# A change to a kernel

A Trainium2 kernel in raw Bass. Each change is traced through the code before it is run; then its result is given, and at the end why.

## The inputs

The reference program's inputs, by name, type and shape:

~~~text
x: float32 [50000, 256]
src: int32 [25000]
dst: int32 [25000]
edge_attr_20: float32 [25000, 20]
L0_gnn_Wf1: float32 [20, 256]
L0_gnn_bf1: float32 [256]
L0_gnn_Wf2: float32 [256, 256]
L0_gnn_bf2: float32 [256]
L0_gnn_Wu1: float32 [256, 256]
L0_gnn_bu1: float32 [256]
L0_gnn_Wu2: float32 [256, 256]
L0_gnn_bu2: float32 [256]
L0_gnn_gamma: float32 [256]
L0_gnn_beta: float32 [256]
L1_gnn_theta_w: float32 [256, 256]
L1_gnn_theta_b: float32 [256]
L1_gnn_phi_w: float32 [256, 256]
L1_gnn_phi_b: float32 [256]
~~~

## The kernel

This version passes the check below. Parts that the changes do not touch are left out, as marked.

~~~python
from contextlib import ExitStack
import concourse.bass as bass
from concourse import mybir
F32 = mybir.dt.float32
BF16 = mybir.dt.bfloat16
I32 = mybir.dt.int32
U32 = mybir.dt.uint32
ALU = mybir.AluOpType
ACT = mybir.ActivationFunctionType
P = 128
SUB = 4
TE = SUB * P
LO = 256
ROUND = 1.5 * 2.0 ** 31
SKIP = 65536.0
EPS = 1e-5
class Tile:
    def __init__(self, c, unroll=1, k=None):
        self.c, self.unroll, self.k = c, unroll, k
        self.n = c if k is None else k * unroll + c
    def slot(self, m):
        return self.c % m
    def turn(self, m):
        return self.c // m if self.k is None else self.k * (self.unroll // m) + self.c // m
def pipeline(eng, count, unroll, stages):
    lags = max(lag for lag, _ in stages)
    def step(c, k=None):
        for lag, body in stages:
            if k is not None or 0 <= c - lag < count:
                body(Tile(c - lag, unroll, k))
    first = lags + max(unroll, 2)
    rounds = (count - first) // unroll
    for c in range(first):
        step(c)
    with eng.Fori(0, rounds) as k:
        for j in range(unroll):
            step(first + j, k)
    for c in range(first + rounds * unroll, count + lags):
        step(c)
def wait(eng, sem, value, most=None):
    if isinstance(value, int):
        if most is not None:
            value = min(value, most)
        if value <= 0:
            return
    eng.wait_ge(sem, value)
def build(nc, x, src, dst, attr, wf1, bf1, wf2, bf2, wu1, bu1, wu2, bu2, gamma, beta,
          theta_w, theta_b, phi_w, phi_b, out):
    N, D = x.shape
    E, G = attr.shape
    KC = D // P
    NT = -(-E // TE)
    COLS = NT * SUB
    EP = NT * TE
    PAD_KEY = N + 47
    assert N <= PAD_KEY < LO * LO and KC == 2 and D == LO
    W0 = 24
    OTHER0, KEY0 = G, G + 2
    W1 = 4
    OTHER1, KEY1 = 0, 2
    R = 10
    NN = N // (P * R)
    TAIL = N - NN * P * R
    assert TAIL <= P
    ctx = ExitStack()
    with ctx:
        def sb(name, shape, dt=F32):
            return ctx.enter_context(nc.sbuf_tensor(name, shape, dt))
        def ps(name, shape, dt=F32):
            return ctx.enter_context(nc.psum_tensor(name, shape, dt))
        def sem(name):
            return ctx.enter_context(nc.semaphore(name))
        sorted0 = nc.dram_tensor("sorted0", (EP + 1, W0), F32).ap()
        sorted1 = nc.dram_tensor("sorted1", (EP + 1, W1), F32).ap()
        d_tab = nc.dram_tensor("d_tab", (N, D), F32).ap()
        x1_tab = nc.dram_tensor("x1_tab", (N, D), F32).ap()
# ... lines 77 to 81 left out
        before = sb("before", [P, P])
        before_b = sb("before_b", [P, P], BF16)
        ones = sb("ones", [P, LO])
# ... lines 85 to 103 left out
        bn_sum = sb("bn_sum", [P, 2, D])
        key_i = sb("key_i", [P, 2, COLS], I32)
        other_i = sb("other_i", [P, 2, COLS], I32)
        part_i = sb("part_i", [P, 2, COLS], I32)
        part_f = sb("part_f", [P, NT, 2, SUB])
        high_b = sb("high_b", [P, COLS], BF16)
        pay1 = sb("pay1", [P, COLS, W1])
# ... lines 111 to 142 left out
        attr_s = h1_xt[:, 0:COLS * G].rearrange("p (t g) -> p t g", g=G)
# ... lines 144 to 147 left out
        sq = sb("sq", [P, 2, SUB, D])
        acc_d = sb("acc_d", [P, SUB, D])
        acc_q = sb("acc_q", [P, SUB, D])
        node_x_all = sb("node_x_all", [P, 2 * R * D])
        node_d_all = sb("node_d_all", [P, 2 * R * D])
        node_x = node_x_all[:, :].rearrange("p (s r d) -> p s r d", s=2, r=R)
        node_d = node_d_all[:, :].rearrange("p (s r d) -> p s r d", s=2, r=R)
        pay0 = node_x_all[:, 0:COLS * W0].rearrange("p (t w) -> p t w", w=W0)
        gathered2 = node_d_all[:, 0:4 * SUB * D].rearrange("p (s g d) -> p s g d", s=4, g=SUB)
        stats = sb("stats", [P, 2, R, 6])
        moment = sb("moment", [P, 2, 5, R])
        spread = sb("spread", [P, 2, 2, R])
        sd = sb("sd", [P, 2, 2, R])
        inv = sb("inv", [P, 2, 2, R])
        neg = sb("neg", [P, 2, 2, R])
        bank = [ps(f"bank{i}", [P, TE]) for i in range(8)]
        s_pad = sem("padding_set")
        s_const = sem("constants_made")
        s_const_v = sem("constants_cast")
        s_key_in = sem("keys_loaded")
        s_attr_in = sem("attributes_loaded")
        s_w_in = sem("weights_loaded")
        s_zero = sem("zeros_made")
        s_fill = sem("d_tab_filled")
# ... lines 172 to 175 left out
        s_z0 = sem("z0_ready")
        s_h0 = sem("h0_in_psum")
        s_h0_v = sem("h0_step")
        s_pay = sem("payload_step")
        def sort_sems(a):
            return {k: sem(f"{k}{a}") for k in (
                "split", "parts_c", "hot_c", "counted", "prefix", "offset", "base_in", "parts_s", "hot_s",
                "high_bank", "high_ready", "ready", "tab_hi_ready", "tab_ready", "added", "looked_up",
                "place_found", "place_ready", "pay_ready", "pay_all")} | {
                    "scattered": [sem(f"scattered{a}_{i}") for i in range(2)]}
        sort_s = [sort_sems(0), sort_sems(1)]
        def layer_sems(a, names):
            return {k: sem(f"{k}{a}") for k in names} | {
                "edges_in": [sem(f"edges_in{a}_{i}") for i in range(4)],
                "gathered": [sem(f"gathered{a}_{i}") for i in range(2)],
                "scattered": [sem(f"rows_scattered{a}_{i}") for i in range(2)]}
# ... lines 192 to 199 left out
        s_bn_sd = sem("batch_norm_sd")
        s_bn_v = sem("batch_norm_variance")
        nd = {k: sem(f"node_{k}") for k in ("step", "stats", "mv", "spread", "sd", "inv", "neg", "rows")}
        nd_in = [sem(f"node_in_{i}") for i in range(2)]
        nd_out = [sem(f"node_out_{i}") for i in range(2)]
        s_pad_row = sem("pad_rows_written")
        sorted_rows = [t[0:EP, :].rearrange("(t s p) w -> t p s w", s=SUB, p=P) for t in (sorted0, sorted1)]
        next_rows = [t[1:EP + 1, :].rearrange("(t s p) w -> t p s w", s=SUB, p=P) for t in (sorted0, sorted1)]
        def node_tiles(t):
            return t[0:NN * P * R, :].rearrange("(t p r) d -> t p r d", p=P, r=R)
        WT = [W0, W1]
        KEY = [KEY0, KEY1]
        OTHER = [OTHER0, OTHER1]
        FULL = E // COLS
        REST = E - FULL * COLS
        def halves(a):
            return part_i[:, a, :].rearrange("p (t s) -> p t s", s=SUB)
        block = ctx.enter_context(nc.Block())
        @block.sync
        def _(sp):
# ... lines 220 to 222 left out
                             arr[0:FULL * COLS].rearrange("(p t) -> p t", t=COLS)).then_inc(s_key_in, 16)
                sp.dma_start(tile[FULL:FULL + 1, slot, 0:REST],
                             arr[FULL * COLS:E].rearrange("(p t) -> p t", p=1)).then_inc(s_key_in, 16)
            sp.dma_start(attr_s[0:FULL, :, :],
                         attr[0:FULL * COLS, :].rearrange("(p t) g -> p t g", t=COLS)).then_inc(s_attr_in, 16)
            sp.dma_start(attr_s[FULL:FULL + 1, 0:REST, :],
                         attr[FULL * COLS:E, :].rearrange("(p t) g -> p t g", p=1)).then_inc(s_attr_in, 16)
# ... lines 230 to 238 left out
            sp.wait_ge(s_const, 8)
            sp.dma_start(sorted0[EP:EP + 1, :], pad_row[:, :]).then_inc(s_pad_row, 16)
            sp.dma_start(sorted1[EP:EP + 1, :], pad_row[:, 0:W1]).then_inc(s_pad_row, 16)
            sp.wait_ge(s_zero, 1)
            with sp.Fori(0, NN) as t:
                sp.dma_start(node_tiles(d_tab)[t], node_d[:, 0, :, :]).then_inc(s_fill, 16)
            sp.dma_start(d_tab[NN * P * R:N, :], node_d[0:TAIL, 0, 0, :]).then_inc(s_fill, 16)
            def load_edges(a, ly):
                def body(t):
                    s = t.slot(4)
                    wait(sp, ly["key_bank"], t.n - 3)
                    wait(sp, ly["tails"], t.n - 3)
                    if a == 0:
                        wait(sp, ly["attr_bank"], t.n - 3)
                    wait(sp, ly["ends"], t.n - 3)
                    if t.k is None and t.c == 0:
                        for i in range(2):
                            sp.wait_ge(sort_s[a]["scattered"][i], 16 * SUB * ((NT + 1 - i) // 2))
                        sp.wait_ge(s_pad_row, 32)
                    sp.dma_start(edge[:, s, :, 0:WT[a]], sorted_rows[a][t.n]).then_inc(ly["edges_in"][s], 16)
                    sp.dma_start(next_key[:, s, :], next_rows[a][t.n][:, :, KEY[a]],
                                 allow_slow_non_contiguous=True).then_inc(ly["edges_in"][s], 16)
                return body
            pipeline(sp, NT, 4, [(0, load_edges(0, l0))])
            def load_nodes(t):
                s = t.slot(2)
                wait(sp, nd_out[s], t.turn(2) * 32)
                sp.dma_start(node_x[:, s, :, :], node_tiles(x)[t.n]).then_inc(nd_in[s], 16)
                sp.dma_start(node_d[:, s, :, :], node_tiles(d_tab)[t.n]).then_inc(nd_in[s], 16)
            def store_nodes(t):
                s = t.slot(2)
                sp.wait_ge(nd["rows"], (t.n + 1) * 1)
                sp.dma_start(node_tiles(x1_tab)[t.n], node_d[:, s, :, :]).then_inc(nd_out[s], 16)
                sp.dma_start(node_tiles(out)[t.n], node_x[:, s, :, :]).then_inc(nd_out[s], 16)
            sp.wait_ge(s_fill, 16 * (NN + 1))
            for i in range(2):
                sp.wait_ge(l0["scattered"][i], 16 * SUB * ((NT + 1 - i) // 2))
            pipeline(sp, NN, 2, [(0, load_nodes), (1, store_nodes)])
            s = NN % 2
            sp.wait_ge(nd_out[s], (NN // 2) * 32)
            sp.dma_start(node_x[0:TAIL, s, 0, :], x[NN * P * R:N, :]).then_inc(nd_in[s], 16)
            sp.dma_start(node_d[0:TAIL, s, 0, :], d_tab[NN * P * R:N, :]).then_inc(nd_in[s], 16)
            sp.wait_ge(nd["rows"], NN + 1)
            sp.dma_start(x1_tab[NN * P * R:N, :], node_d[0:TAIL, s, 0, :]).then_inc(nd_out[s], 16)
            sp.dma_start(out[NN * P * R:N, :], node_x[0:TAIL, s, 0, :]).then_inc(nd_out[s], 16)
            pipeline(sp, NT, 4, [(0, load_edges(1, l1))])
        @block.gpsimd
        def _(pool):
# ... lines 287 to 299 left out
            def scatter_payload(a, so, table):
                def body(t):
                    s = t.slot(2)
                    pool.wait_ge(so["pay_ready"], t.n + 1)
                    pool.wait_ge(so["place_ready"], t.n + 1)
                    pool.nop(nofuse=True)
                    for g in range(SUB):
                        pool.indirect_dma_start(
                            out=table, out_offset=bass.IndirectOffsetOnAxis(
                                ap=place_i[:, s, g:g + 1].bitcast(U32), axis=0),
                            in_=pay_t[:, s, g, 0:WT[a]], in_offset=None).then_inc(so["scattered"][s], 16)
                return body
            def gather(idx, table, to, done):
                for g in range(SUB):
                    pool.indirect_dma_start(
                        out=to[:, g, :], out_offset=None, in_=table,
                        in_offset=bass.IndirectOffsetOnAxis(ap=idx[g], axis=0)).then_inc(done, 16)
            def scatter_tails(table, ready, rows, sems):
                def body(t):
                    s = t.slot(2)
                    pool.wait_ge(ready[0], ready[1] * (t.n + 1))
                    pool.nop(nofuse=True)
                    for g in range(SUB):
                        pool.indirect_dma_start(
                            out=table, out_offset=bass.IndirectOffsetOnAxis(
                                ap=tail_i[:, t.slot(4), g:g + 1].bitcast(U32), axis=0),
                            in_=rows[:, s, g, :], in_offset=None, bounds_check=N - 1,
                            oob_is_err=False).then_inc(sems[s], 16)
                return body
# ... lines 329 to 333 left out
                pool.nop(nofuse=True)
                gather([ends_i[:, t.slot(4), 0, g:g + 1].bitcast(U32) for g in range(SUB)], x,
                       gathered[:, s], l0["gathered"][s])
            pool.wait_ge(s_fill, 16 * (NN + 1))
            pipeline(pool, NT, 4, [(0, gather0), (3, scatter_tails(d_tab, (l0["d"], 2), d_rows, l0["scattered"]))])
            pipeline(pool, NT, 2, [(0, scatter_payload(1, sort_s[1], sorted1))])
            def gather1(t):
                s = t.slot(2)
                wait(pool, l1["xt_bank"], 2 * (t.n - 1))
                wait(pool, l1["sum"], 2 * (t.n - 3))
                pool.wait_ge(l1["ends"], t.n + 1)
                pool.nop(nofuse=True)
                q = t.slot(4)
                gather([ends_i[:, q, 0, g:g + 1].bitcast(U32) for g in range(SUB)], x1_tab,
                       gathered[:, s], l1["gathered"][s])
                gather([ends_i[:, q, 1, g:g + 1].bitcast(U32) for g in range(SUB)], x1_tab,
                       gathered2[:, q], l1["gathered"][s])
            for s in range(2):
                pool.wait_ge(nd_out[s], 32 * ((NN + 1 + 1 - s) // 2))
            pipeline(pool, NT, 4, [(0, gather1), (3, scatter_tails(out, (l1["rows"], 1), sq, l1["scattered"]))])
            for i in range(2):
                pool.wait_ge(l1["scattered"][i], 16 * SUB * ((NT + 1 - i) // 2))
# ... lines 356 to 359 left out
        def _(pe):
            def sort(a, so):
                pe.matmul(tab_bank[:, :], zeros_b[:, 0:P], zeros_b[:, :], start=True, stop=False, skip_group_check=True)
                def add_counts(s, last_sem):
                    for g in range(SUB):
                        for c in range(2):
                            mm = pe.matmul(tab_bank[:, c * LO:(c + 1) * LO], hot_hi[:, s, g, c * P:(c + 1) * P],
                                           hot_lo[:, s, g, :], start=False, stop=(g == SUB - 1 and c == 1),
                                           skip_group_check=True)
                    mm.then_inc(last_sem, 1)
                def count(t):
                    pe.wait_ge(so["hot_c"], t.n + 1)
                    add_counts(t.slot(2), so["counted"])
                pipeline(pe, NT, 2, [(0, count)])
                pe.wait_ge(so["prefix"], 4)
                pe.matmul(off_bank[:, 0:2], before[:, :], tot[:, :], start=True, stop=False, skip_group_check=True)
                pe.matmul(off_bank[:, 1:2], ones[:, 0:P], tot[:, 0:1], start=False, stop=True,
                          skip_group_check=True).then_inc(so["offset"], 1)
                pe.wait_ge(so["prefix"], 7)
                pe.matmul(tab_bank[:, 0:LO], ident[:, :], base[:, 0, :], start=True, stop=False, skip_group_check=True)
                pe.matmul(tab_bank[:, LO:2 * LO], ident[:, :], base[:, 1, :], start=False, stop=False,
                          skip_group_check=True).then_inc(so["base_in"], 1)
                def high_rows(t):
                    wait(pe, so["high_ready"], t.n - 1)
                    for g in range(SUB):
                        mm = pe.transpose(high_bank[t.slot(2)][:, g * P:(g + 1) * P],
                                          high_b[:, bass.ds(t.n * SUB + g, 1)].to_broadcast([P, P]), ident_b[:, :])
                    mm.then_inc(so["high_bank"], 1)
                def look_up(t):
                    s = t.slot(2)
                    pe.wait_ge(so["tab_ready"], t.n + 1)
                    pe.wait_ge(so["hot_s"], t.n + 1)
                    add_counts(s, so["added"])
                    pe.wait_ge(so["ready"], t.n + 1)
                    wait(pe, so["place_found"], t.n - 1)
                    for g in range(SUB):
                        to = bank[4 + 2 * s + g // 2][:, (g % 2) * LO:(g % 2 + 1) * LO]
                        for c in range(2):
                            hot = hot_hi_t[:, s, c, g * P:(g + 1) * P]
                            pe.matmul(to, hot, tab_hi[:, s, c * LO:(c + 1) * LO], start=(c == 0), stop=False)
                            pe.matmul(to, hot, tab_lo[:, s, c * LO:(c + 1) * LO], start=False, stop=False)
                        for e in range(g + 1):
                            mm = pe.matmul(to, earlier[:, s, e, g * P:(g + 1) * P], hot_lo[:, s, e, :],
                                           start=False, stop=(e == g))
                    mm.then_inc(so["looked_up"], 1)
                pipeline(pe, NT, 2, [(0, high_rows), (1, look_up)])
            pe.wait_ge(s_const, 8)
            pe.wait_ge(s_const_v, 5)
            pe.wait_ge(s_w_in, 16 * 14)
            pe.wait_ge(s_w2, 1)
            for j, w in enumerate((theta_n, phi_n)):
# ... lines 411 to 418 left out
            mm.then_inc(s_h0, 1)
            pe.wait_ge(s_wt_used, 4)
            pe.wait_ge(s_h0_v, 2)
            sort(0, sort_s[0])
            pe.wait_ge(sort_s[0]["place_found"], NT)
            L = l0
            def keys_attrs(t):
# ... lines 426 to 500 left out
                                   start=(g == 0), stop=(g == SUB - 1))
            mm.then_inc(s_sum, 1)
            pe.wait_ge(s_bn, 1)
            sort(1, sort_s[1])
            pe.wait_ge(sort_s[1]["place_found"], NT)
            M = l1
            def edge_rows(t):
                s = t.slot(2)
# ... lines 509 to 553 left out
        def _(act):
# ... lines 555 to 561 left out
                for c in range(KC):
                    act.copy(w[:, c, :], bank[1 + 2 * j + c][:, 0:D]).then_inc(s_wt_used, 1)
            act.wait_ge(s_attr_in, 32)
            act.copy(pay0[:, :, 0:G], attr_s[:, :, :]).then_inc(s_pay, 1)
            def sort(a, so, pay):
                def high_copy(t):
                    s = t.slot(2)
                    act.wait_ge(so["high_bank"], t.n + 1)
                    wait(act, so["ready"], t.n - 1)
                    act.copy(high_row[:, s, :], high_bank[s]).then_inc(so["high_ready"], 1)
                def lay_out(t):
                    s = t.slot(2)
                    wait(act, so["scattered"][s], 64 * t.turn(2))
                    act.copy(pay_t[:, s, :, 0:WT[a]],
                             pay[:, bass.ds(t.n * SUB, SUB), :]).then_inc(so["pay_ready"], 1)
                act.wait_ge(so["pay_all"], 3)
                pipeline(act, NT, 2, [(0, high_copy), (1, lay_out)])
            act.wait_ge(s_pay, 1)
            sort(0, sort_s[0], pay0)
            L = l0
            def keys_attrs(t):
                s = t.slot(2)
                wait(act, L["same"], t.n - 1)
                if not (t.k is None and t.c == 0):
                    act.wait_ge(L["key_row"], t.n)
                    act.copy(key_row[:, s, 0:1], key_row[:, 1 - s, TE:TE + 1])
                act.wait_ge(L["key_bank"], t.n + 1)
                act.copy(key_row[:, s, 1:TE + 1], bank[4][:, :]).then_inc(L["key_row"], 1)
                act.wait_ge(L["attr_bank"], t.n + 1)
                act.copy(attr_t[:, :], bank[5][0:G, :]).then_inc(L["attr_t"], 1)
# ... lines 592 to 619 left out
            act.wait_ge(s_bn_v, 1)
            act.activation(bn_tmp[:, :], bn_tmp[:, :], ACT.Sqrt).then_inc(s_bn_sd, 1)
            def roots(t, rows=P, r=R):
                s = t.slot(2)
                act.wait_ge(nd["spread"], t.n + 1)
                act.activation(sd[0:rows, s, :, 0:r], spread[0:rows, s, :, 0:r], ACT.Sqrt).then_inc(nd["sd"], 1)
            def norm_rows(t, rows=P, r=R):
                s = t.slot(2)
                act.wait_ge(nd["neg"], t.n + 1)
                for j in range(r):
                    act.activation(node_x[0:rows, s, j, :], node_d[0:rows, s, j, :], ACT.Identity,
                                   scale=inv[0:rows, s, 1, j:j + 1], bias=neg[0:rows, s, 1, j:j + 1])
                for j in range(r):
                    mm = act.activation(node_d[0:rows, s, j, :], node_d[0:rows, s, j, :], ACT.Identity,
                                        scale=inv[0:rows, s, 0, j:j + 1], bias=neg[0:rows, s, 0, j:j + 1])
                mm.then_inc(nd["rows"], 1)
            pipeline(act, NN, 2, [(0, roots), (0, norm_rows)])
            roots(Tile(NN), TAIL, 1)
            norm_rows(Tile(NN), TAIL, 1)
            sort(1, sort_s[1], pay1)
            M = l1
            def best_norm(t):
                s = t.slot(2)
                act.wait_ge(M["spread"], t.n + 1)
                act.activation(sd[:, s, 0, 0:SUB], spread[:, s, 0, 0:SUB], ACT.Sqrt).then_inc(M["sd"], 1)
                act.wait_ge(M["neg"], t.n + 1)
                wait(act, M["scattered"][s], 64 * t.turn(2))
                for g in range(SUB):
                    mm = act.activation(sq[:, s, g, :], d_rows[:, s, g, :], ACT.Identity,
                                        scale=inv[:, s, 0, g:g + 1], bias=neg[:, s, 0, g:g + 1])
                mm.then_inc(M["rows"], 1)
# ... lines 651 to 672 left out
        @block.vector
        def _(dve):
            dve.memset(key_i[:, :, :], PAD_KEY)
            dve.memset(attr_s[:, :, :], 0.0)
            dve.memset(other_i[:, :, :], 0).then_inc(s_pad, 1)
            dve.memset(node_d[:, 0, :, :], 0.0).then_inc(s_zero, 1)
            dve.memset(zeros_b[:, :], 0.0).then_inc(s_const_v, 1)
            dve.memset(acc_d[:, :, :], 0.0)
            dve.memset(acc_q[:, :, :], 0.0)
            dve.memset(pay0[:, :, G:W0], 0.0)
            dve.memset(key_row[:, 0, 0:1], -1.0).then_inc(s_prep, 1)
            dve.wait_ge(s_const, 8)
            dve.tensor_copy(iota_b[:, :], iota_f[:, :]).then_inc(s_const_v, 1)
            dve.tensor_copy(ident_b[:, :], ident[:, :]).then_inc(s_const_v, 1)
            dve.tensor_copy(before_b[:, :], before[:, :]).then_inc(s_const_v, 1)
            dve.wait_ge(s_key_in, 16 * 8)
            dve.memset(pay1[:, :, :], 0.0).then_inc(s_const_v, 1)
            dve.wait_ge(s_const_v, 5)
            dve.wait_ge(s_prep, 1)
            def split(a, so, pay, w):
                dve.tensor_scalar(part_i[:, 0, :], key_i[:, a, :], 8, None, ALU.logical_shift_right)
                dve.tensor_scalar(part_i[:, 1, :], key_i[:, a, :], LO - 1, None, ALU.bitwise_and).then_inc(so["split"], 1)
                dve.wait_ge(so["split"], 1)
                dve.tensor_copy(part_f[:, :, 0, :], halves(0))
                dve.tensor_copy(high_b[:, :], part_i[:, 0, :])
                dve.tensor_copy(part_f[:, :, 1, :], halves(1)).then_inc(so["split"], 1)
                dve.tensor_copy(pay[:, :, KEY[a]], key_i[:, a, :]).then_inc(so["pay_all"], 1)
                dve.tensor_copy(pay[:, :, OTHER[a]], other_i[:, a, :]).then_inc(so["pay_all"], 1)
                if a == 1:
                    dve.tensor_copy(pay[:, :, OTHER[a] + 1], other_i[:, 0, :]).then_inc(so["pay_all"], 1)
                else:
                    dve.tensor_copy(pay[:, :, W0 - 1], key_i[:, a, :]).then_inc(so["pay_all"], 1)
                dve.wait_ge(so["split"], 2)
            def one_hots(t, so, parts_sem, hot_sem):
                s = t.slot(2)
                dve.tensor_copy(parts[:, s, :, :], part_f[:, bass.ds(t.n, 1), :, :].rearrange(
                    "p a c s -> p (a c) s")).then_inc(so[parts_sem], 1)
                dve.wait_ge(so[parts_sem], t.n + 1)
                for g in range(SUB):
                    dve.tensor_scalar(hot_hi[:, s, g, :], iota_b[:, :], parts[:, s, 0, g:g + 1], None, ALU.is_equal)
                    mm = dve.tensor_scalar(hot_lo[:, s, g, :], iota_b[:, :], parts[:, s, 1, g:g + 1], None, ALU.is_equal)
                mm.then_inc(so[hot_sem], 1)
# ... lines 715 to 770 left out
                    wait(dve, so["scattered"][s], 64 * t.turn(2))
                    dve.tensor_copy(place_i[:, s, :], place_f[:, s, :]).then_inc(so["place_ready"], 1)
                pipeline(dve, NT, 2, [(1, read_table), (2, find_place), (0, prepare)])
            split(0, sort_s[0], pay0, W0)
            dve.wait_ge(s_w_in, 16 * 14)
            dve.tensor_tensor(phi_n[:, :, :], phi_n[:, :, :], theta_n[:, :, :], ALU.subtract).then_inc(s_w2, 1)
            dve.tensor_tensor(cols[:, 5, :], cols[:, 3, :], cols[:, 4, :], ALU.add)
# ... lines 778 to 802 left out
            L = l0
# ... lines 804 to 820 left out
                dve.tensor_tensor(acc_q[:, :, :], acc_q[:, :, :], sq[:, s, :, :], ALU.add).then_inc(L["stats"], 1)
            def keys0(t):
                tails(t, L, KEY0)
                compare_keys(t, L)
# ... lines 825 to 842 left out
            def bn(ins):
                steps[0] += 1
                ins.then_inc(s_bn, 1)
                dve.wait_ge(s_bn, steps[0])
# ... lines 847 to 854 left out
            bn(dve.tensor_tensor(bn_scale[:, :], bn_tmp[:, :], rows_b[:, 1, :], ALU.mult))
            bn(dve.tensor_tensor(bn_tmp[:, :], bn_sum[:, 0, :], bn_scale[:, :], ALU.mult))
            bn(dve.tensor_tensor(bn_shift[:, :], rows_b[:, 2, :], bn_tmp[:, :], ALU.subtract))
            def moments(sem_of, t, rows, r):
                s = t.slot(2)
                st = stats[0:rows, s, 0:r, :].rearrange("p r k -> p k r")
                mo = moment[0:rows, s, :, 0:r]
                dve.wait_ge(sem_of["stats"], t.n + 1)
                dve.tensor_tensor(mo[:, 0, :], st[:, 1, :], st[:, 4, :], ALU.add)
                dve.tensor_tensor(mo[:, 1, :], st[:, 1, :], st[:, 4, :], ALU.subtract)
                dve.tensor_tensor(mo[:, 2, :], st[:, 2, :], st[:, 5, :], ALU.add).then_inc(sem_of["mv"], 1)
                dve.wait_ge(sem_of["mv"], 3 * t.n + 1)
                dve.scalar_tensor_tensor(out=mo[:, 3, :], in0=mo[:, 1, :], scalar=0.25, in1=mo[:, 1, :],
                                         op0=ALU.mult, op1=ALU.mult).then_inc(sem_of["mv"], 1)
                dve.wait_ge(sem_of["mv"], 3 * t.n + 2)
                dve.scalar_tensor_tensor(out=mo[:, 4, :], in0=mo[:, 2, :], scalar=1.0 / D, in1=mo[:, 3, :],
                                         op0=ALU.mult, op1=ALU.add).then_inc(sem_of["mv"], 1)
                dve.wait_ge(sem_of["mv"], 3 * t.n + 3)
            def node(t, rows=P, r=R):
                s = t.slot(2)
                xr, dr = node_x[0:rows, s, 0:r, :], node_d[0:rows, s, 0:r, :]
                def wide(v):
                    return v[0:rows, :].rearrange("p (a d) -> p a d", a=1).to_broadcast([rows, r, D])
                dve.wait_ge(nd_in[s], 32 * t.turn(2) + 32)
                dve.tensor_tensor(dr, dr, wide(bn_scale), ALU.mult).then_inc(nd["step"], 1)
                dve.wait_ge(nd["step"], 3 * t.n + 1)
                dve.scalar_tensor_tensor(out=dr, in0=xr, scalar=2.0, in1=dr, op0=ALU.mult, op1=ALU.add).then_inc(nd["step"], 1)
                dve.wait_ge(nd["step"], 3 * t.n + 2)
                dve.tensor_tensor(dr, dr, wide(bn_shift), ALU.add).then_inc(nd["step"], 1)
                dve.wait_ge(nd["step"], 3 * t.n + 3)
                for j in range(r):
                    mm = dve.bn_stats(stats[0:rows, s, j, :], node_d[0:rows, s, j, :])
                mm.then_inc(nd["stats"], 1)
                moments(nd, t, rows, r)
                dve.tensor_scalar(spread[0:rows, s, 0, 0:r], moment[0:rows, s, 4, 0:r], EPS, None, ALU.add)
                dve.tensor_scalar(spread[0:rows, s, 1, 0:r], moment[0:rows, s, 4, 0:r], 1.0 + EPS, EPS * EPS,
                                  ALU.mult, ALU.add).then_inc(nd["spread"], 1)
            def node_scales(t, rows=P, r=R):
                s = t.slot(2)
                dve.wait_ge(nd["sd"], t.n + 1)
                dve.reciprocal(inv[0:rows, s, :, 0:r], sd[0:rows, s, :, 0:r]).then_inc(nd["inv"], 1)
                dve.wait_ge(nd["inv"], t.n + 1)
                for j in range(2):
                    mm = dve.scalar_tensor_tensor(out=neg[0:rows, s, j, 0:r], in0=moment[0:rows, s, 0, 0:r], scalar=-0.5,
                                                  in1=inv[0:rows, s, j, 0:r], op0=ALU.mult, op1=ALU.mult)
                mm.then_inc(nd["neg"], 1)
            pipeline(dve, NN, 2, [(0, node), (0, node_scales)])
            node(Tile(NN), TAIL, 1)
            node_scales(Tile(NN), TAIL, 1)
            split(1, sort_s[1], pay1, W1)
            sort(1, sort_s[1])
            M = l1
            dve.memset(key_row[:, 0, 0:1], -1.0).then_inc(s_prep, 1)
            dve.wait_ge(s_prep, 2)
            def last_rows(t):
# ... lines 910 to 917 left out
                    dve.wait_ge(M["sum"], 2 * t.n + g // 2 + 1)
                    mm = dve.bn_stats(stats[:, s, g, :], d_rows[:, s, g, :])
                mm.then_inc(M["stats"], 1)
                moments(M, t, P, SUB)
                dve.tensor_scalar(spread[:, s, 0, 0:SUB], moment[:, s, 4, 0:SUB], EPS, None, ALU.add).then_inc(M["spread"], 1)
                dve.wait_ge(M["sd"], t.n + 1)
                dve.reciprocal(inv[:, s, 0, 0:SUB], sd[:, s, 0, 0:SUB]).then_inc(M["inv"], 1)
# ... lines 925 to 927 left out
            def keys1(t):
                tails(t, M, KEY1)
                compare_keys(t, M)
# ... lines 931 to 942 left out
_INS = ['x', 'src', 'dst', 'edge_attr_20', 'L0_gnn_Wf1', 'L0_gnn_bf1', 'L0_gnn_Wf2', 'L0_gnn_bf2', 'L0_gnn_Wu1',
        'L0_gnn_bu1', 'L0_gnn_Wu2', 'L0_gnn_bu2', 'L0_gnn_gamma', 'L0_gnn_beta', 'L1_gnn_theta_w', 'L1_gnn_theta_b',
        'L1_gnn_phi_w', 'L1_gnn_phi_b']
_OUTS = [((50000, 256), 'float32')]
def kernel(**inputs):
# ... lines 948 to 953 left out
    for name in _INS:
        a = _np.ascontiguousarray(inputs[name])
        arrays[f"in_{name}_dram"] = a
        args.append(nc.dram_tensor(f"in_{name}_dram", a.shape, _mybir.dt.from_np(a.dtype), kind="ExternalInput").ap())
    for i, (shape, dtype) in enumerate(_OUTS):
        dt = _mybir.dt.from_np(_np.dtype(dtype))
        args.append(nc.dram_tensor(f"out_{i}_dram", shape, dt, kind="ExternalOutput").ap())
# ... lines 961 to 964 left out
~~~

## The check

Each version is built for the chip and then run in the instruction-level simulator with its race detector on. The run must end, and the outputs must be finite and agree with the reference within bounds. A version can fail by a data race, a semaphore race, a deadlock, NaN or inf, wrong values, a read of memory that it has not written, or a refusal by the build. The simulator fills memory that was never written with NaN and refuses most reads of bytes that still belong to an earlier tile. The race detector takes semaphore waits and drains, with what follows from them, as order. Queue order serves between TensorE's matmuls and transposes, except in the row-tile case below; on another engine it does not order a compute instruction's write after an earlier compute instruction's read, whatever the distance. It also counts as data races, when nothing orders them, two engines on one PSUM bank and 32-partition quadrant, reads included; two matmuls from different row tiles of one tiling mode into one bank and quadrant; and two Pool instructions in which different Q7 cores both read or both write the same 16 partitions, the cores being counted from each operand's start partition. A wait on an engine's compute instruction covers its earlier compute instructions. Most reads of SBUF or PSUM bytes last written under another tensor's name are refused, padding included.

## Change 1, to the kernel above

~~~diff
--- before.py
+++ after.py
@@ -58,10 +58,13 @@
     OTHER0, KEY0 = G, G + 2
     W1 = 4
     OTHER1, KEY1 = 0, 2
-    R = 10
+    R = 5
+    SLOTS = 4
     NN = N // (P * R)
     TAIL = N - NN * P * R
-    assert TAIL <= P
+    ZR = 2 * R
+    NZ = N // (P * ZR)
+    assert TAIL <= P and N - NZ * P * ZR == TAIL
     ctx = ExitStack()
     with ctx:
         def sb(name, shape, dt=F32):
@@ -104,6 +107,10 @@
         bn_sum = sb("bn_sum", [P, 2, D])
         key_i = sb("key_i", [P, 2, COLS], I32)
         other_i = sb("other_i", [P, 2, COLS], I32)
+        next_dst = sb("next_dst", [P, COLS], I32)
+        inversions = sb("inversions", [P, COLS])
+        out_of_order = sb("out_of_order", [P, 2])
+        out_of_order_i = sb("out_of_order_i", [P, 2], I32)
         part_i = sb("part_i", [P, 2, COLS], I32)
         part_f = sb("part_f", [P, NT, 2, SUB])
         high_b = sb("high_b", [P, COLS], BF16)
@@ -148,18 +155,18 @@
         sq = sb("sq", [P, 2, SUB, D])
         acc_d = sb("acc_d", [P, SUB, D])
         acc_q = sb("acc_q", [P, SUB, D])
-        node_x_all = sb("node_x_all", [P, 2 * R * D])
-        node_d_all = sb("node_d_all", [P, 2 * R * D])
-        node_x = node_x_all[:, :].rearrange("p (s r d) -> p s r d", s=2, r=R)
-        node_d = node_d_all[:, :].rearrange("p (s r d) -> p s r d", s=2, r=R)
+        node_x_all = sb("node_x_all", [P, SLOTS * R * D])
+        node_d_all = sb("node_d_all", [P, SLOTS * R * D])
+        node_x = node_x_all[:, :].rearrange("p (s r d) -> p s r d", s=SLOTS, r=R)
+        node_d = node_d_all[:, :].rearrange("p (s r d) -> p s r d", s=SLOTS, r=R)
         pay0 = node_x_all[:, 0:COLS * W0].rearrange("p (t w) -> p t w", w=W0)
         gathered2 = node_d_all[:, 0:4 * SUB * D].rearrange("p (s g d) -> p s g d", s=4, g=SUB)
-        stats = sb("stats", [P, 2, R, 6])
-        moment = sb("moment", [P, 2, 5, R])
-        spread = sb("spread", [P, 2, 2, R])
-        sd = sb("sd", [P, 2, 2, R])
-        inv = sb("inv", [P, 2, 2, R])
-        neg = sb("neg", [P, 2, 2, R])
+        stats = sb("stats", [P, SLOTS, R, 6])
+        moment = sb("moment", [P, SLOTS, 5, R])
+        spread = sb("spread", [P, SLOTS, 2, R])
+        sd = sb("sd", [P, SLOTS, 2, R])
+        inv = sb("inv", [P, SLOTS, 2, R])
+        neg = sb("neg", [P, SLOTS, 2, R])
         bank = [ps(f"bank{i}", [P, TE]) for i in range(8)]
         s_pad = sem("padding_set")
         s_const = sem("constants_made")
@@ -181,7 +188,7 @@
             return {k: sem(f"{k}{a}") for k in (
                 "split", "parts_c", "hot_c", "counted", "prefix", "offset", "base_in", "parts_s", "hot_s",
                 "high_bank", "high_ready", "ready", "tab_hi_ready", "tab_ready", "added", "looked_up",
-                "place_found", "place_ready", "pay_ready", "pay_all")} | {
+                "place_found", "place_ready", "pay_ready")} | {
                     "scattered": [sem(f"scattered{a}_{i}") for i in range(2)]}
         sort_s = [sort_sems(0), sort_sems(1)]
         def layer_sems(a, names):
@@ -200,9 +207,13 @@
         s_bn_sd = sem("batch_norm_sd")
         s_bn_v = sem("batch_norm_variance")
         nd = {k: sem(f"node_{k}") for k in ("step", "stats", "mv", "spread", "sd", "inv", "neg", "rows")}
-        nd_in = [sem(f"node_in_{i}") for i in range(2)]
-        nd_out = [sem(f"node_out_{i}") for i in range(2)]
+        nd_in = [sem(f"node_in_{i}") for i in range(SLOTS)]
+        nd_out = [sem(f"node_out_{i}") for i in range(SLOTS)]
         s_pad_row = sem("pad_rows_written")
+        s_order = sem("order_step")
+        s_order_pe = sem("inversions_summed")
+        s_in_order = sem("edges_stored_in_order")
+        s_placed1 = sem("sorted1_complete")
         sorted_rows = [t[0:EP, :].rearrange("(t s p) w -> t p s w", s=SUB, p=P) for t in (sorted0, sorted1)]
         next_rows = [t[1:EP + 1, :].rearrange("(t s p) w -> t p s w", s=SUB, p=P) for t in (sorted0, sorted1)]
         def node_tiles(t):
@@ -223,6 +234,10 @@
                              arr[0:FULL * COLS].rearrange("(p t) -> p t", t=COLS)).then_inc(s_key_in, 16)
                 sp.dma_start(tile[FULL:FULL + 1, slot, 0:REST],
                              arr[FULL * COLS:E].rearrange("(p t) -> p t", p=1)).then_inc(s_key_in, 16)
+            sp.dma_start(next_dst[0:FULL, :],
+                         dst[1:FULL * COLS + 1].rearrange("(p t) -> p t", t=COLS)).then_inc(s_key_in, 16)
+            sp.dma_start(next_dst[FULL:FULL + 1, 0:REST - 1],
+                         dst[FULL * COLS + 1:E].rearrange("(p t) -> p t", p=1)).then_inc(s_key_in, 16)
             sp.dma_start(attr_s[0:FULL, :, :],
                          attr[0:FULL * COLS, :].rearrange("(p t) g -> p t g", t=COLS)).then_inc(s_attr_in, 16)
             sp.dma_start(attr_s[FULL:FULL + 1, 0:REST, :],
@@ -239,10 +254,15 @@
             sp.wait_ge(s_const, 8)
             sp.dma_start(sorted0[EP:EP + 1, :], pad_row[:, :]).then_inc(s_pad_row, 16)
             sp.dma_start(sorted1[EP:EP + 1, :], pad_row[:, 0:W1]).then_inc(s_pad_row, 16)
+            sp.wait_ge(s_pay, 2)
+            sp.wait_ge(s_order, 3)
+            sp.dma_start(sorted1[0:EP, :].rearrange("(p t) w -> p (t w)", p=P),
+                         pay1[:, :, :].rearrange("p t w -> p (t w)")).then_inc(s_in_order, 16)
             sp.wait_ge(s_zero, 1)
-            with sp.Fori(0, NN) as t:
-                sp.dma_start(node_tiles(d_tab)[t], node_d[:, 0, :, :]).then_inc(s_fill, 16)
-            sp.dma_start(d_tab[NN * P * R:N, :], node_d[0:TAIL, 0, 0, :]).then_inc(s_fill, 16)
+            zero_tiles = d_tab[0:NZ * P * ZR, :].rearrange("(t p r) d -> t p (r d)", p=P, r=ZR)
+            with sp.Fori(0, NZ) as t:
+                sp.dma_start(zero_tiles[t], node_d_all[:, 0:ZR * D]).then_inc(s_fill, 16)
+            sp.dma_start(d_tab[NZ * P * ZR:N, :], node_d_all[0:TAIL, 0:D]).then_inc(s_fill, 16)
             def load_edges(a, ly):
                 def body(t):
                     s = t.slot(4)
@@ -252,7 +272,7 @@
                         wait(sp, ly["attr_bank"], t.n - 3)
                     wait(sp, ly["ends"], t.n - 3)
                     if t.k is None and t.c == 0:
-                        for i in range(2):
+                        for i in range(2 * (a == 0)):
                             sp.wait_ge(sort_s[a]["scattered"][i], 16 * SUB * ((NT + 1 - i) // 2))
                         sp.wait_ge(s_pad_row, 32)
                     sp.dma_start(edge[:, s, :, 0:WT[a]], sorted_rows[a][t.n]).then_inc(ly["edges_in"][s], 16)
@@ -261,26 +281,19 @@
                 return body
             pipeline(sp, NT, 4, [(0, load_edges(0, l0))])
             def load_nodes(t):
-                s = t.slot(2)
-                wait(sp, nd_out[s], t.turn(2) * 32)
+                s = t.slot(SLOTS)
+                wait(sp, nd_out[s], t.turn(SLOTS) * 32)
                 sp.dma_start(node_x[:, s, :, :], node_tiles(x)[t.n]).then_inc(nd_in[s], 16)
                 sp.dma_start(node_d[:, s, :, :], node_tiles(d_tab)[t.n]).then_inc(nd_in[s], 16)
-            def store_nodes(t):
-                s = t.slot(2)
-                sp.wait_ge(nd["rows"], (t.n + 1) * 1)
-                sp.dma_start(node_tiles(x1_tab)[t.n], node_d[:, s, :, :]).then_inc(nd_out[s], 16)
-                sp.dma_start(node_tiles(out)[t.n], node_x[:, s, :, :]).then_inc(nd_out[s], 16)
-            sp.wait_ge(s_fill, 16 * (NN + 1))
+            sp.wait_ge(s_fill, 16 * (NZ + 1))
             for i in range(2):
                 sp.wait_ge(l0["scattered"][i], 16 * SUB * ((NT + 1 - i) // 2))
-            pipeline(sp, NN, 2, [(0, load_nodes), (1, store_nodes)])
-            s = NN % 2
-            sp.wait_ge(nd_out[s], (NN // 2) * 32)
+            pipeline(sp, NN, SLOTS, [(0, load_nodes)])
+            s = NN % SLOTS
+            sp.wait_ge(nd_out[s], (NN // SLOTS) * 32)
             sp.dma_start(node_x[0:TAIL, s, 0, :], x[NN * P * R:N, :]).then_inc(nd_in[s], 16)
             sp.dma_start(node_d[0:TAIL, s, 0, :], d_tab[NN * P * R:N, :]).then_inc(nd_in[s], 16)
-            sp.wait_ge(nd["rows"], NN + 1)
-            sp.dma_start(x1_tab[NN * P * R:N, :], node_d[0:TAIL, s, 0, :]).then_inc(nd_out[s], 16)
-            sp.dma_start(out[NN * P * R:N, :], node_x[0:TAIL, s, 0, :]).then_inc(nd_out[s], 16)
+            sp.wait_ge(s_placed1, 1)
             pipeline(sp, NT, 4, [(0, load_edges(1, l1))])
         @block.gpsimd
         def _(pool):
@@ -334,9 +347,14 @@
                 pool.nop(nofuse=True)
                 gather([ends_i[:, t.slot(4), 0, g:g + 1].bitcast(U32) for g in range(SUB)], x,
                        gathered[:, s], l0["gathered"][s])
-            pool.wait_ge(s_fill, 16 * (NN + 1))
+            pool.wait_ge(s_fill, 16 * (NZ + 1))
             pipeline(pool, NT, 4, [(0, gather0), (3, scatter_tails(d_tab, (l0["d"], 2), d_rows, l0["scattered"]))])
-            pipeline(pool, NT, 2, [(0, scatter_payload(1, sort_s[1], sorted1))])
+            pool.wait_ge(s_in_order, 16)
+            with pool.If(pool.value_load(out_of_order_i[0:1, 0:1]) > 0):
+                pipeline(pool, NT, 2, [(0, scatter_payload(1, sort_s[1], sorted1))])
+                for i in range(2):
+                    pool.wait_ge(sort_s[1]["scattered"][i], 16 * SUB * ((NT + 1 - i) // 2))
+            pool.sem_inc(s_placed1, 1)
             def gather1(t):
                 s = t.slot(2)
                 wait(pool, l1["xt_bank"], 2 * (t.n - 1))
@@ -348,8 +366,8 @@
                        gathered[:, s], l1["gathered"][s])
                 gather([ends_i[:, q, 1, g:g + 1].bitcast(U32) for g in range(SUB)], x1_tab,
                        gathered2[:, q], l1["gathered"][s])
-            for s in range(2):
-                pool.wait_ge(nd_out[s], 32 * ((NN + 1 + 1 - s) // 2))
+            for s in range(SLOTS):
+                pool.wait_ge(nd_out[s], 32 * ((NN + 1 + SLOTS - 1 - s) // SLOTS))
             pipeline(pool, NT, 4, [(0, gather1), (3, scatter_tails(out, (l1["rows"], 1), sq, l1["scattered"]))])
             for i in range(2):
                 pool.wait_ge(l1["scattered"][i], 16 * SUB * ((NT + 1 - i) // 2))
@@ -404,7 +422,9 @@
                     mm.then_inc(so["looked_up"], 1)
                 pipeline(pe, NT, 2, [(0, high_rows), (1, look_up)])
             pe.wait_ge(s_const, 8)
-            pe.wait_ge(s_const_v, 5)
+            pe.wait_ge(s_const_v, 4)
+            pe.wait_ge(s_order, 2)
+            pe.matmul(bank[7][:, 0:1], ones[:, 0:P], out_of_order[:, 0:1], start=True, stop=True).then_inc(s_order_pe, 1)
             pe.wait_ge(s_w_in, 16 * 14)
             pe.wait_ge(s_w2, 1)
             for j, w in enumerate((theta_n, phi_n)):
@@ -419,6 +439,7 @@
             mm.then_inc(s_h0, 1)
             pe.wait_ge(s_wt_used, 4)
             pe.wait_ge(s_h0_v, 2)
+            pe.wait_ge(s_order, 3)
             sort(0, sort_s[0])
             pe.wait_ge(sort_s[0]["place_found"], NT)
             L = l0
@@ -501,8 +522,9 @@
                                    start=(g == 0), stop=(g == SUB - 1))
             mm.then_inc(s_sum, 1)
             pe.wait_ge(s_bn, 1)
-            sort(1, sort_s[1])
-            pe.wait_ge(sort_s[1]["place_found"], NT)
+            with pe.If(pe.value_load(out_of_order_i[0:1, 0:1]) > 0):
+                sort(1, sort_s[1])
+                pe.wait_ge(sort_s[1]["place_found"], NT)
             M = l1
             def edge_rows(t):
                 s = t.slot(2)
@@ -574,9 +596,9 @@
                     wait(act, so["scattered"][s], 64 * t.turn(2))
                     act.copy(pay_t[:, s, :, 0:WT[a]],
                              pay[:, bass.ds(t.n * SUB, SUB), :]).then_inc(so["pay_ready"], 1)
-                act.wait_ge(so["pay_all"], 3)
                 pipeline(act, NT, 2, [(0, high_copy), (1, lay_out)])
-            act.wait_ge(s_pay, 1)
+            act.wait_ge(s_pay, 3)
+            act.wait_ge(s_order, 3)
             sort(0, sort_s[0], pay0)
             L = l0
             def keys_attrs(t):
@@ -620,11 +642,11 @@
             act.wait_ge(s_bn_v, 1)
             act.activation(bn_tmp[:, :], bn_tmp[:, :], ACT.Sqrt).then_inc(s_bn_sd, 1)
             def roots(t, rows=P, r=R):
-                s = t.slot(2)
+                s = t.slot(SLOTS)
                 act.wait_ge(nd["spread"], t.n + 1)
                 act.activation(sd[0:rows, s, :, 0:r], spread[0:rows, s, :, 0:r], ACT.Sqrt).then_inc(nd["sd"], 1)
             def norm_rows(t, rows=P, r=R):
-                s = t.slot(2)
+                s = t.slot(SLOTS)
                 act.wait_ge(nd["neg"], t.n + 1)
                 for j in range(r):
                     act.activation(node_x[0:rows, s, j, :], node_d[0:rows, s, j, :], ACT.Identity,
@@ -633,10 +655,20 @@
                     mm = act.activation(node_d[0:rows, s, j, :], node_d[0:rows, s, j, :], ACT.Identity,
                                         scale=inv[0:rows, s, 0, j:j + 1], bias=neg[0:rows, s, 0, j:j + 1])
                 mm.then_inc(nd["rows"], 1)
-            pipeline(act, NN, 2, [(0, roots), (0, norm_rows)])
+            def store_nodes(t):
+                s = t.slot(SLOTS)
+                act.wait_ge(nd["rows"], t.n + 1)
+                act.dma_start(node_tiles(x1_tab)[t.n], node_d[:, s, :, :]).then_inc(nd_out[s], 16)
+                act.dma_start(node_tiles(out)[t.n], node_x[:, s, :, :]).then_inc(nd_out[s], 16)
+            pipeline(act, NN, SLOTS, [(0, roots), (1, norm_rows), (2, store_nodes)])
             roots(Tile(NN), TAIL, 1)
             norm_rows(Tile(NN), TAIL, 1)
-            sort(1, sort_s[1], pay1)
+            s = NN % SLOTS
+            act.wait_ge(nd["rows"], NN + 1)
+            act.dma_start(x1_tab[NN * P * R:N, :], node_d[0:TAIL, s, 0, :]).then_inc(nd_out[s], 16)
+            act.dma_start(out[NN * P * R:N, :], node_x[0:TAIL, s, 0, :]).then_inc(nd_out[s], 16)
+            with act.If(act.value_load(out_of_order_i[0:1, 0:1]) > 0):
+                sort(1, sort_s[1], pay1)
             M = l1
             def best_norm(t):
                 s = t.slot(2)
@@ -673,6 +705,7 @@
         @block.vector
         def _(dve):
             dve.memset(key_i[:, :, :], PAD_KEY)
+            dve.memset(next_dst[:, :], PAD_KEY)
             dve.memset(attr_s[:, :, :], 0.0)
             dve.memset(other_i[:, :, :], 0).then_inc(s_pad, 1)
             dve.memset(node_d[:, 0, :, :], 0.0).then_inc(s_zero, 1)
@@ -680,28 +713,22 @@
             dve.memset(acc_d[:, :, :], 0.0)
             dve.memset(acc_q[:, :, :], 0.0)
             dve.memset(pay0[:, :, G:W0], 0.0)
+            dve.memset(pay1[:, :, :], 0.0)
             dve.memset(key_row[:, 0, 0:1], -1.0).then_inc(s_prep, 1)
             dve.wait_ge(s_const, 8)
             dve.tensor_copy(iota_b[:, :], iota_f[:, :]).then_inc(s_const_v, 1)
             dve.tensor_copy(ident_b[:, :], ident[:, :]).then_inc(s_const_v, 1)
             dve.tensor_copy(before_b[:, :], before[:, :]).then_inc(s_const_v, 1)
-            dve.wait_ge(s_key_in, 16 * 8)
-            dve.memset(pay1[:, :, :], 0.0).then_inc(s_const_v, 1)
-            dve.wait_ge(s_const_v, 5)
+            dve.wait_ge(s_key_in, 16 * 10)
+            dve.wait_ge(s_const_v, 4)
             dve.wait_ge(s_prep, 1)
-            def split(a, so, pay, w):
+            def split(a, so):
                 dve.tensor_scalar(part_i[:, 0, :], key_i[:, a, :], 8, None, ALU.logical_shift_right)
                 dve.tensor_scalar(part_i[:, 1, :], key_i[:, a, :], LO - 1, None, ALU.bitwise_and).then_inc(so["split"], 1)
                 dve.wait_ge(so["split"], 1)
                 dve.tensor_copy(part_f[:, :, 0, :], halves(0))
                 dve.tensor_copy(high_b[:, :], part_i[:, 0, :])
                 dve.tensor_copy(part_f[:, :, 1, :], halves(1)).then_inc(so["split"], 1)
-                dve.tensor_copy(pay[:, :, KEY[a]], key_i[:, a, :]).then_inc(so["pay_all"], 1)
-                dve.tensor_copy(pay[:, :, OTHER[a]], other_i[:, a, :]).then_inc(so["pay_all"], 1)
-                if a == 1:
-                    dve.tensor_copy(pay[:, :, OTHER[a] + 1], other_i[:, 0, :]).then_inc(so["pay_all"], 1)
-                else:
-                    dve.tensor_copy(pay[:, :, W0 - 1], key_i[:, a, :]).then_inc(so["pay_all"], 1)
                 dve.wait_ge(so["split"], 2)
             def one_hots(t, so, parts_sem, hot_sem):
                 s = t.slot(2)
@@ -771,7 +798,17 @@
                     wait(dve, so["scattered"][s], 64 * t.turn(2))
                     dve.tensor_copy(place_i[:, s, :], place_f[:, s, :]).then_inc(so["place_ready"], 1)
                 pipeline(dve, NT, 2, [(1, read_table), (2, find_place), (0, prepare)])
-            split(0, sort_s[0], pay0, W0)
+            dve.tensor_copy(pay0[:, :, KEY0], key_i[:, 0, :])
+            dve.tensor_copy(pay0[:, :, OTHER0], other_i[:, 0, :]).then_inc(s_pay, 1)
+            dve.tensor_tensor(inversions[:, :], key_i[:, 1, :], next_dst[:, :], ALU.is_gt).then_inc(s_order, 1)
+            dve.wait_ge(s_order, 1)
+            dve.tensor_reduce(out_of_order[:, 0:1], inversions[:, :], mybir.AxisListType.X, ALU.add).then_inc(s_order, 1)
+            dve.wait_ge(s_order_pe, 1)
+            dve.tensor_scalar(out_of_order_i[:, 0:1], bank[7][:, 0:1], 1.0, None, ALU.min).then_inc(s_order, 1)
+            dve.tensor_copy(pay1[:, :, KEY1], key_i[:, 1, :])
+            dve.tensor_copy(pay1[:, :, OTHER1], other_i[:, 1, :])
+            dve.tensor_copy(pay1[:, :, OTHER1 + 1], other_i[:, 0, :]).then_inc(s_pay, 1)
+            split(0, sort_s[0])
             dve.wait_ge(s_w_in, 16 * 14)
             dve.tensor_tensor(phi_n[:, :, :], phi_n[:, :, :], theta_n[:, :, :], ALU.subtract).then_inc(s_w2, 1)
             dve.tensor_tensor(cols[:, 5, :], cols[:, 3, :], cols[:, 4, :], ALU.add)
@@ -855,8 +892,7 @@
             bn(dve.tensor_tensor(bn_scale[:, :], bn_tmp[:, :], rows_b[:, 1, :], ALU.mult))
             bn(dve.tensor_tensor(bn_tmp[:, :], bn_sum[:, 0, :], bn_scale[:, :], ALU.mult))
             bn(dve.tensor_tensor(bn_shift[:, :], rows_b[:, 2, :], bn_tmp[:, :], ALU.subtract))
-            def moments(sem_of, t, rows, r):
-                s = t.slot(2)
+            def moments(sem_of, t, s, rows, r):
                 st = stats[0:rows, s, 0:r, :].rearrange("p r k -> p k r")
                 mo = moment[0:rows, s, :, 0:r]
                 dve.wait_ge(sem_of["stats"], t.n + 1)
@@ -871,11 +907,11 @@
                                          op0=ALU.mult, op1=ALU.add).then_inc(sem_of["mv"], 1)
                 dve.wait_ge(sem_of["mv"], 3 * t.n + 3)
             def node(t, rows=P, r=R):
-                s = t.slot(2)
+                s = t.slot(SLOTS)
                 xr, dr = node_x[0:rows, s, 0:r, :], node_d[0:rows, s, 0:r, :]
                 def wide(v):
                     return v[0:rows, :].rearrange("p (a d) -> p a d", a=1).to_broadcast([rows, r, D])
-                dve.wait_ge(nd_in[s], 32 * t.turn(2) + 32)
+                dve.wait_ge(nd_in[s], 32 * t.turn(SLOTS) + 32)
                 dve.tensor_tensor(dr, dr, wide(bn_scale), ALU.mult).then_inc(nd["step"], 1)
                 dve.wait_ge(nd["step"], 3 * t.n + 1)
                 dve.scalar_tensor_tensor(out=dr, in0=xr, scalar=2.0, in1=dr, op0=ALU.mult, op1=ALU.add).then_inc(nd["step"], 1)
@@ -885,12 +921,12 @@
                 for j in range(r):
                     mm = dve.bn_stats(stats[0:rows, s, j, :], node_d[0:rows, s, j, :])
                 mm.then_inc(nd["stats"], 1)
-                moments(nd, t, rows, r)
+                moments(nd, t, s, rows, r)
                 dve.tensor_scalar(spread[0:rows, s, 0, 0:r], moment[0:rows, s, 4, 0:r], EPS, None, ALU.add)
                 dve.tensor_scalar(spread[0:rows, s, 1, 0:r], moment[0:rows, s, 4, 0:r], 1.0 + EPS, EPS * EPS,
                                   ALU.mult, ALU.add).then_inc(nd["spread"], 1)
             def node_scales(t, rows=P, r=R):
-                s = t.slot(2)
+                s = t.slot(SLOTS)
                 dve.wait_ge(nd["sd"], t.n + 1)
                 dve.reciprocal(inv[0:rows, s, :, 0:r], sd[0:rows, s, :, 0:r]).then_inc(nd["inv"], 1)
                 dve.wait_ge(nd["inv"], t.n + 1)
@@ -898,11 +934,12 @@
                     mm = dve.scalar_tensor_tensor(out=neg[0:rows, s, j, 0:r], in0=moment[0:rows, s, 0, 0:r], scalar=-0.5,
                                                   in1=inv[0:rows, s, j, 0:r], op0=ALU.mult, op1=ALU.mult)
                 mm.then_inc(nd["neg"], 1)
-            pipeline(dve, NN, 2, [(0, node), (0, node_scales)])
+            pipeline(dve, NN, SLOTS, [(0, node), (1, node_scales)])
             node(Tile(NN), TAIL, 1)
             node_scales(Tile(NN), TAIL, 1)
-            split(1, sort_s[1], pay1, W1)
-            sort(1, sort_s[1])
+            with dve.If(dve.value_load(out_of_order_i[0:1, 0:1]) > 0):
+                split(1, sort_s[1])
+                sort(1, sort_s[1])
             M = l1
             dve.memset(key_row[:, 0, 0:1], -1.0).then_inc(s_prep, 1)
             dve.wait_ge(s_prep, 2)
@@ -918,7 +955,7 @@
                     dve.wait_ge(M["sum"], 2 * t.n + g // 2 + 1)
                     mm = dve.bn_stats(stats[:, s, g, :], d_rows[:, s, g, :])
                 mm.then_inc(M["stats"], 1)
-                moments(M, t, P, SUB)
+                moments(M, t, s, P, SUB)
                 dve.tensor_scalar(spread[:, s, 0, 0:SUB], moment[:, s, 4, 0:SUB], EPS, None, ALU.add).then_inc(M["spread"], 1)
                 dve.wait_ge(M["sd"], t.n + 1)
                 dve.reciprocal(inv[:, s, 0, 0:SUB], sd[:, s, 0, 0:SUB]).then_inc(M["inv"], 1)
~~~

### Trace

1. The diff in order.
 - Constants: R 10 to 5, SLOTS=4, ZR=10, NZ; the assert is extended.
 - New SBUF: next_dst, inversions, out_of_order, out_of_order_i.
 - node_x, node_d, stats, moment, spread, sd, inv, neg get SLOTS slots.
 - Semaphores: pay_all goes; nd_in and nd_out become four; s_order, s_order_pe, s_in_order, s_placed1 arrive.
 - SP: two next_dst loads on s_key_in; a pay1 to sorted1 store; the d_tab fill rewritten over `node_d_all[:, 0:ZR * D]`; load_edges(1) waits on s_placed1; node stores leave SP.
 - Pool: fill count NZ+1; scatter under If; nd_out waits for four slots.
 - PE: bank[7] sum, s_order waits, sort(1) under If.
 - ACT: waits s_pay 3 and s_order 3; store_nodes; lags 0, 1, 2; sort under If.
 - DVE: next_dst memset; pay1 memset moved; payload copies moved out of split; inversion test; slots; lag 1 for node_scales; sort under If.

2. Constants. N=50000 from `_OUTS`. P*R=640, NN=78, TAIL=80. P*ZR=1280, NZ=39, remainder 80. Both assert terms hold. node_x_all and node_d_all are SLOTS*R*D = 5120 floats, as 2*10*256 was. gathered2 needs 4096 and still fits.

3. next_dst. Edge p*COLS+t is paired with dst at the next index; the last edge and all padding keep PAD_KEY, so neither counts as an inversion. The memset stands before the DVE instruction that increments s_pad. SP's wait for s_pad would be in the omitted lines 220-222. The s_key_in total is 8+2 = 10 DMAs, and DVE waits for 160. That only the full count means landed data is what the Trainium skill states on DMA semaphores. Which array fills key_i slot 1 is also omitted.

4. Does `sp.wait_ge(s_pay, 2)` let SP store pay1 early? Three increments exist: ACT's attribute copy, DVE's pay0 copies and DVE's pay1 copies. ACT plus pay0 would make 2 with pay1 unwritten. The ACT copy, however, follows its reads of bank[1..4]. PE fills those only after `pe.wait_ge(s_w2, 1)`, and DVE increments s_w2 after the pay1 copies and split(0). ACT's wait for PE is among lines 555-561, and such a read needs one. ACT's increment is therefore third, and 2 means both DVE groups. The suspicion closes on the s_w2 chain.

5. bank[7]. PE waits s_order 2, so out_of_order is written; ones is covered by s_const 8. DVE waits s_order_pe before reading the bank. PE's next writes follow s_w2, which DVE raises after that read, so no bank conflict arises. out_of_order_i column 0 is written with s_order 3, and only [0:1, 0:1] is loaded.

6. value_load order. PE and ACT wait s_order 3 directly. Pool waits s_in_order, whose DMA follows SP's s_order 3 wait. DVE loads long after consuming sort(0) results from PE, which itself waited s_order 3. All four loads are covered.

7. Start-up cycle check. DVE needs s_key_in and PE's bank[7] sum; PE needs s_const 8, s_const_v 4 (zeros_b, iota_b, ident_b, before_b) and s_order 2. SP's new waits, s_pay 2 and s_order 3, come after the key loads. DVE reaches both increments before its s_w_in wait. No cycle appears.

8. The d_tab fill. SP:
 `sp.wait_ge(s_zero, 1)`
 `sp.dma_start(zero_tiles[t], node_d_all[:, 0:ZR * D])`
 The source is columns 0 to 2559 on 128 partitions. Who writes them first? The only printed writer before s_zero is the unchanged line `dve.memset(node_d[:, 0, :, :], 0.0).then_inc(s_zero, 1)`. node_d is now viewed with s=4, r=5, so slot 0 is 5*256 = 1280 floats, columns 0 to 1279. Under R=10 the same line covered 2560.
 Columns 1280 to 2559 are slot 1. Could another writer reach them first? load_nodes into node_d comes after the fill on SP and after `s_fill` reaches 16*40. gathered2 is written only after nd_out. pay0 lies in node_x_all, and attr_s is a view of h1_xt. None precedes the fill.

9. Running the fill by hand. Trip 0: each partition sends 10 rows to d_tab; rows r=0..4 come from zeroed bytes and r=5..9 from bytes never written. Trip 20 and trip 38 do the same. The tail reads columns 0 to 255 of 80 partitions, which are zeroed. Every main trip reads half its source unwritten, on every schedule. The simulator holds NaN there, so half the main d_tab rows receive it unless scatter_tails overwrites them; node would carry a remainder into bn_stats and out. The unwritten read comes first.

10. Node pipeline. Slot 2 takes tiles 2 to 74 before the tail, 19 of them, and `nd_out[s], (NN // SLOTS) * 32` is 19*32. Pool's formula gives 20, 20, 20, 19 for slots 0 to 3, matching 79 tiles including the tail in slot 2. With k, turn(4) is k + c//4. Load of tile c waits on the store of c-4, which ACT issues at step c-2; DVE's node(c) and ACT's roots(c) stay ahead of it, so nothing locks. store_nodes waits nd["rows"] before both DMAs.

11. The If regions. In the ordered branch sorted1 holds the straight pay1 copy, and `pool.sem_inc(s_placed1, 1)` follows the s_in_order wait. In the other branch the scatters start after that wait and are waited in full before the increment. pay1's padding is zeroed before its copies. This closes as far as printed; layer 1's bank use after a skipped sort is partly omitted.

12. Weighing. The s_pay, bank[7], slot and If questions close. The fill is certain: a view narrowed to 1280 floats is zeroed while 2560 are read. It occurs early, before layer 0's scatter, and depends on no timing. The expected first failure is a read of never-written SBUF in the first fill DMA; NaN downstream is the same fault seen later.

Verdict before the run: it reads memory that it has not written, or goes out of bounds (chance of passing: 4 in 100).

### Result

The version read memory that it had not written, or went out of bounds.

~~~text
RuntimeError: Attempt to read data for sbuf tensor node_d_all (id: 81) accessed memory that's partially uninitialized
~~~

## Trying a fix

Steps 8 and 9 found this fault. The message's `node_d_all` is the source `node_d_all[:, 0:ZR * D]`; "partially uninitialized" fits 1280 of its 2560 columns zeroed under `R = 5`. The memset must cover the fill's whole range, so both should use one slice.

~~~diff
--- before.py
+++ after.py
@@ -709,5 +709,5 @@
             dve.memset(attr_s[:, :, :], 0.0)
             dve.memset(other_i[:, :, :], 0).then_inc(s_pad, 1)
-            dve.memset(node_d[:, 0, :, :], 0.0).then_inc(s_zero, 1)
+            dve.memset(node_d_all[:, 0:ZR * D], 0.0).then_inc(s_zero, 1)
             dve.memset(zeros_b[:, :], 0.0).then_inc(s_const_v, 1)
             dve.memset(acc_d[:, :, :], 0.0)
~~~

The memset now writes exactly the 2560 columns that every fill DMA reads, and `s_zero` still orders the two. The first node loads into slots 0 and 1 wait for `s_fill` at 16 * 40, so the wider write meets no load. No count or allocation changes. The remaining risk is a fault hidden behind the early stop, chiefly in the If regions or in left-out waits on the reduced `s_const_v` total; the printed waits look complete. Chance of passing: 77 in 100.

The patched version passed the check.

The pass confirms that the patch cures the fault: the memset and the source of the main fill now name one slice, with no added wait and no part of the change given up; the patched version was not run on a chip. Which side of the If regions ran is not shown. The forecast's "every fill DMA reads" is false: the tail DMA takes only `node_d_all[0:TAIL, 0:D]`, 256 columns.

## Why change 1 failed

The rule is the check's own: a DMA's read of SBUF bytes that were never written is refused. Before the change, memset and fill named one view, `node_d[:, 0, :, :]`, so the zeroed and the read range agreed whatever R was. The change moved only the reader to the flat tensor.

On a chip, the fill would copy stale SBUF into 39*128*5 = 24960 `d_tab` rows, and `load_nodes` reads any row that `scatter_tails` did not overwrite (not run; how many such rows exist depends on `src`).

The trace in hindsight. The trace's verdict was right. Step 8 decided it, and step 9 followed the DMA trips; both hold. Step 10 gives a wrong reason: `node` waits on `nd_in` for the load of tile c, so node(c) and roots(c) come after the store of c-4, not ahead of it; nothing locks because that store needs only tiles up to c-2, whose loads stand earlier on SP. The failing run stopped at the fill and said nothing of the later steps. The patched version passed with those lines unchanged, so no race on the shared `s_pay` and no deadlock in the node pipeline was reported. Step 4 still rests partly on left-out ACT and PE lines, and steps 3 and 11 on omitted lines for which array fills `key_i` slot 1 and for the bank use after a skipped sort.

To carry over. When a change re-slots a buffer by altering a constant, recount in elements every unchanged line that writes through the old view, and compare it with what each reader now takes.
